# A change to a kernel

A Trainium2 kernel in raw Bass. Each change is traced through the code before it is run; then its result is given, and at the end why.

## The inputs

From the reference program:

~~~python
kernel_name = 'mk_vit_tower_postln_d1_tok_img1024_r4_1ee1a2'
~~~

The reference program's inputs, by name, type and shape:

~~~text
x: float32 [64, 3, 96, 96]
L0_tok_W: float32 [256, 768]
L0_tok_b: float32 [256]
L0_tok_cls_token: float32 [1, 1, 256]
L0_tok_pos_enc: float32 [1, 37, 256]
L0_attn_W_in: float32 [1024, 256]
L0_attn_conv_w: float32 [512, 1, 4]
L0_attn_conv_b: float32 [512]
L0_attn_W_x: float32 [33, 512]
L0_attn_W_dt: float32 [512, 1]
L0_attn_b_dt: float32 [512]
L0_attn_A_log: float32 [512, 16]
L0_attn_D_param: float32 [512]
L0_attn_W_out: float32 [256, 512]
L0_ffn_gate_w: float32 [32, 256]
L0_ffn_expert_gate: float32 [32, 128, 256]
L0_ffn_expert_up: float32 [32, 128, 256]
L0_ffn_expert_down: float32 [32, 256, 128]
L0_ffn_shared_gate_w: float32 [128, 256]
L0_ffn_shared_up_w: float32 [128, 256]
L0_ffn_shared_down_w: float32 [256, 128]
~~~

## The kernel

This version passes the check below. Parts that the changes do not touch are left out, as marked.

~~~python
from contextlib import ExitStack
import concourse.bass as bass
from concourse import mybir
F32 = mybir.dt.float32
BF16 = mybir.dt.bfloat16
I32 = mybir.dt.int32
U32 = mybir.dt.uint32
ALU = mybir.AluOpType
ACT = mybir.ActivationFunctionType
AX = mybir.AxisListType
P = 128
IMAGES, CHANNELS, SIDE, PATCH = 64, 3, 96, 16
GRID = SIDE // PATCH
PATCHES = GRID * GRID
TOKENS = PATCHES + 1
ROWS_ALL = IMAGES * TOKENS
FEATS = CHANNELS * PATCH * PATCH
DM, DI, STATES, TAPS = 256, 512, 16, 4
EXPERTS, TOPK, GROUPS, TOPG, HID = 32, 8, 8, 4, 128
PER_GROUP = EXPERTS // GROUPS
TI = 6
TILES = -(-IMAGES // TI)
N = TI * TOKENS
HALF = N // 2
NP = TI * PATCHES
KF, KM, KI = FEATS // P, DM // P, DI // P
FIRST_IMAGES = IMAGES - (TILES - 1) * TI
ROWS = 2 * STATES
SPLIT = 3 * ROWS
SPLITS = 4
BLOCKS = (ROWS_ALL * TOPK + EXPERTS * (P - 1)) // P
ROW = DM + EXPERTS
EW = 3 * DM
# ... lines 34 to 44 stand in the diff
AHEAD = XG - 3
AT_BASE, AT_ADD, AT_STATS, AT_SHIFT, AT_OUT, AT_SEND = -1, 5, 17, 23, 24, 28
LAST_ROWS = tuple((b, TOPK - 1 - j) for j in range(3) for b in range(2)) + tuple((b, k) for b in range(2) for k in (4, 3, 2, 1, 0))
LAST_HALF = 11
LOGITS = 2 * N
# ... lines 50 to 53 left out
def width(t):
    return TOKENS * images(t)
def half(t):
    return width(t) // 2
def row0(t):
    return 0 if t == 0 else FIRST_IMAGES * TOKENS + N * (t - 1)
def scatter_rows(t):
    return -(-half(t) // 16) * 16
def blocks_by(t):
    return ((row0(t) + width(t)) * TOPK + EXPERTS * (P - 1)) // P
def pieces_of(t):
    cut = half(t) // 16 * 16
    return (0, cut), (cut, half(t))
def token_rows(rows, t):
    return rows[row0(t):row0(t) + width(t), :].rearrange("(b p) d -> p b d", b=2)
# ... lines 69 to 75 stand in the diff
        def ps(name):
            return ctx.enter_context(nc.psum_tensor(name, [P, 512], F32))
        def sem(name):
            return ctx.enter_context(nc.semaphore(name))
        arena = sb("arena", [P, ARENA])
        taken = [0]
        def carve(n):
            taken[0] += n
            return arena[:, taken[0] - n:taken[0]]
        tokw = carve(KF * DM).rearrange("p (k d) -> p k d", k=KF)
        patches = carve(KF * NP)
        inw_x = carve(KM * DI).rearrange("p (k d) -> p k d", k=KM)
        diag_w = carve(KI * TAPS * P).rearrange("p (c a d) -> p c a d", c=KI, a=TAPS)
        x_d = carve(2 * N)
        xw = carve(KI * SPLIT).rearrange("p (c a r) -> p c a r", c=KI, a=3)
        dtw = carve(KI * P).rearrange("p (c d) -> p c d", c=KI)
        logs, soft, small, series = (carve(KI * N) for _ in range(4))
        x2 = [carve(KI * N) for _ in range(2)]
        delta_odd, du_odd = carve(KI * N), carve(KI * N)
        assert taken[0] <= ARENA - 10 * KI * N and ARENA - 10 * KI * N >= EARLY_EXPERTS * EW
        taken[0] = ARENA - 10 * KI * N
        at_drive = taken[0]
# ... lines 98 to 104 stand in the diff
        inw_z = sb("inw_z", [P, KM, DI])
        outw = sb("outw", [P, KI, DM])
        gatew = sb("gatew", [P, KM, EXPERTS])
        sharedw = sb("sharedw", [P, EW])
# ... lines 109 to 120 left out
        before = sb("before", [P, P])
# ... lines 122 to 124 left out
        sel = sb("sel", [SPLIT, ROWS, P], BF16)
        bias_rows = sb("bias_rows", [SPLIT, DI], BF16)
        bias_mid = sb("bias_mid", [SPLIT, DI], BF16)
        one_rows = sb("one_rows", [SPLIT, N], BF16)
# ... lines 129 to 132 left out
        mixer_own = sb("mixer_own", [P, 5, KI * N])
        z_raw, z2, gated, delta_even, du_even = (mixer_own[:, n] for n in range(5))
        delta, du = [delta_even, delta_odd], [du_even, du_odd]
        bc_rows = [sb(f"bc_rows{q}", [SPLIT, N], BF16) for q in range(2)]
        rest = sb("rest", [SPLIT, N])
# ... lines 138 to 196 left out
        assert XG * ROW + YS * DM <= 5 * KI * N
        xt = [sb(f"xt{q}", [P, DM]) for q in range(2)]
        silu_g = [sb(f"silu_g{q}", [P, HID]) for q in range(2)]
# ... lines 200 to 205 stand in the diff
        D = [ps("D0"), ps("D1")]
        F = ps("F")
        K = ps("K")
        PX, PG, PH, PY = Y, BC, D, [F, K]
        def pair(bank, t):
            return bank[:, 0:2 * width(t)].rearrange("p (c n) -> p c n", c=2)
# ... lines 212 to 241 left out
        bc_split = sem("bc_split")
        dt_taken = sem("dt_taken")
        soft_exp = sem("soft_exp")
        small_done = sem("small_done")
        series_done = sem("series_done")
        product_done = sem("product_done")
        soft_ln = sem("soft_ln")
        soft_sum = sem("soft_sum")
# ... lines 250 to 256 stand in the diff
        scan_done = sem("scan_done")
        read_done = sem("read_done")
# ... lines 259 to 278 left out
        winv_done = sem("winv_done")
# ... lines 280 to 299 left out
        scattered_last = [sem(f"scattered_last{k}") for k in range(TOPK)]
        expert_done = sem("expert_done")
# ... lines 302 to 308 stand in the diff
        gu_done = sem("gu_done")
        g_silu = sem("g_silu")
# ... lines 311 to 328 left out
        CONV_LOADS = [(inw_x, w_in_x), (convw[:], conv_w),
                      (bias, conv_b.broadcast_to([SPLIT, DI]))]
        MIXER_LOADS = [(inw_z[:], w_in_z), (alog[:], a_log), (xw_raw[:], w_x), (dpar[:], d_par), (dt_scale[:], w_dt),
                       (dt_bias[:], b_dt)]
        LATER_LOADS = [(outw[:], w_out), (gatew[:], gate_w), (sharedw[:], shared)]
# ... lines 334 to 338 left out
        FILLS = 6
        def by_pool(g):
            return g % STATES not in OWN
        def pooled(g):
            return sum(by_pool(n) for n in range(g))
        def scattered_by(t):
            return 16 * 16 * (t // 2 + 1)
        def refine(pool, h, step, done, ready):
            nc.gpsimd.tensor_scalar(var_eps[0:h], mv[0:h, :, 1], EPS, None, ALU.add).then_inc(step, 1)
            nc.gpsimd.tensor_scalar(shift[0:h], mv[0:h, :, 0], -1.0, None, ALU.mult).then_inc(step, 1)
# ... lines 349 to 351 left out
            nc.gpsimd.tensor_tensor(shift[0:h], shift[0:h], rstd[0:h], ALU.mult).then_inc(ready, 1)
# ... lines 353 to 358 left out
        def _(sp):
            sp.dma_start(tokw, w_tok).then_inc(tokw_in, 16)
            sp.dma_start(cut_patches(patches, 0), x[0][:, :, 0:PATCHES * images(0)]).then_inc(patches_in, 16)
            for to, of in EMBED_LOADS:
                sp.dma_start(to, of).then_inc(embed_in, 16)
            for to, of in CONV_LOADS:
                sp.dma_start(to, of).then_inc(conv_in, 16)
            for to, of in MIXER_LOADS:
                sp.dma_start(to, of).then_inc(mixer_in, 16)
            for to, of in LATER_LOADS:
                sp.dma_start(to, of).then_inc(later_in, 16)
            def load_patches(n):
                sp.wait_ge(tok_done, KM * n)
                sp.dma_start(cut_patches(patches, n), x[n]).then_inc(patches_in, 16)
            def send_base(t):
                sp.wait_ge(base_done, t + 1)
                for lo, hi in pieces_of(t):
                    sp.dma_start(token_rows(bases, t)[lo:hi], base[lo:hi]).then_inc(base_sent, 16)
            load_patches(1)
            load_patches(2)
            sp.wait_ge(filler_step, 1)
            whole = BLOCKS // FILLS
            for f in range(FILLS):
                lo, hi = f * whole, BLOCKS if f == FILLS - 1 else (f + 1) * whole
                sp.dma_start(pool_rows[lo * P:hi * P, :].rearrange("(b p) d -> p b d", p=P),
                             filler[:, None, :].broadcast_to([P, hi - lo, ROW])).then_inc(filled, 16)
# ... lines 385 to 389 left out
            sp.wait_ge(x_added, TILES)
            sp.wait_ge(du_done, TILES)
# ... lines 392 to 398 stand in the diff
                if t == 0:
                    sp.wait_ge(base_sent, 32 * TILES)
                if t >= TOT:
                    sp.wait_ge(out_sent[t % TOT], 32 * (t // TOT))
                for lo, hi in pieces_of(t):
                    sp.dma_start(total[t % TOT][lo:hi], token_rows(bases, t)[lo:hi]).then_inc(base_in[t % TOT], 16)
            def send(t):
                sp.wait_ge(out_done, 2 * t + 2)
                for lo, hi in pieces_of(t):
                    sp.dma_start(token_rows(out, t)[lo:hi], total[t % TOT][lo:hi]).then_inc(out_sent[t % TOT], 16)
            for b in range(BLOCKS + XG):
                if b >= XG:
                    sp.wait_ge(ys_done, b - XG + 1)
                    sp.dma_start(y_rows[(b - XG) * P:(b - XG + 1) * P, :], ys[(b - XG) % YS]).then_inc(written[(b - XG) % YS], 16)
                if b < TOPK:
                    sp.wait_ge(scattered_last[TOPK - 1 - b], 32)
                if b == TOPK:
                    send_base(TILES - 1)
                if b < BLOCKS:
                    sp.dma_start(xg[b % XG], pool_rows[b * P:(b + 1) * P, :]).then_inc(block_in[b % XG], 16)
# ... lines 419 to 427 left out
            for b in range(2):
                sp.wait_ge(out_done, 2 * last + b + 1)
                for lo, hi in pieces_of(last):
                    sp.dma_start(token_rows(out, last)[lo:hi, b], total[last % TOT][lo:hi, b]).then_inc(out_sent[last % TOT], 16)
            for q in range(YS):
                sp.wait_ge(written[q], 16 * ((BLOCKS - 1 - q) // YS + 1))
            for q in range(TOT):
                sp.wait_ge(out_sent[q], 32 * ((TILES - 1 - q) // TOT + 1 + (q == last % TOT)))
        @block.gpsimd
        def _(pool):
# ... lines 438 to 474 left out
            def allocation(t):
# ... lines 476 to 496 left out
                in_turn(nc.gpsimd.tensor_scalar(full_rows[:], had[:], float(P), None, ALU.mult))
# ... lines 498 to 500 left out
                in_turn(nc.gpsimd.tensor_tensor(in_old[0:h], in_old[0:h], both(off_diff, h), ALU.mult))
                in_turn(nc.gpsimd.tensor_tensor(slot1[0:h], rank[0:h], both(new_off, h), ALU.add))
                in_turn(nc.gpsimd.tensor_tensor(slot1[0:h], slot1[0:h], in_old[0:h], ALU.add))
                nc.gpsimd.tensor_tensor(slot1[0:h], slot1[0:h], chosen[0:h], ALU.mult).then_inc(slots_done, 1)
                assert done[0] == ALLOC * (t + 1)
                yield
            def close(t):
# ... lines 508 to 514 left out
                in_turn(nc.gpsimd.tensor_tensor(opened[:], opened[:], off_diff[:], ALU.mult))
# ... lines 516 to 525 left out
            def scatter(t, b, k, landed):
                q, r = t % 2, scatter_rows(t)
                nc.gpsimd.indirect_dma_start(
# ... lines 529 to 542 stand in the diff
                pool.wait_ge(soft_sum, n + 1)
                nc.gpsimd.tensor_tensor(cut(small, n), cut(small, n), cut(series, n), ALU.mult).then_inc(product_done, 1)
            def refine_mixed(t):
# ... lines 546 to 549 left out
            def pieces(i, s):
                t, n = i - 1, i + 1
                back, mix, front = i >= 1, 0 <= i < TILES, n < TILES
                first, second = ALLOCATE if front else ALLOCATE_LAST
                if back and mix and s == first:
                    allocating[0] = allocation(t)
                if back and mix and s in (first, second):
                    next(allocating[0])
                if i >= 2 and mix:
                    of = SCATTERS if front else SCATTERS_LAST
                    for at in range(sum(of[:s]), sum(of[:s + 1])):
                        if at == 0:
                            rows_ready(i - 2)
                        scatter(i - 2, at // TOPK, at % TOPK, scattered[i % 2])
                if back and front and s == 15:
                    close(t)
            allocating = [None]
            for i in range(-1, TILES):
                for s in range(STATES):
                    g = STATES * i + s
                    if i >= 1 and s == 5:
# ... lines 571 to 579 stand in the diff
                    pool.wait_ge(last_eps, 1)
                    nc.gpsimd.tensor_tensor(rstd[0:HALF], var_eps[0:HALF], minus_half[0:HALF], ALU.pow).then_inc(last_root, 1)
                scatter(TILES - 2, at // TOPK, at % TOPK, scattered[(TILES - 2) % 2])
# ... lines 583 to 586 left out
            def gather(t, k, b, landed):
                r = scatter_rows(t)
                nc.gpsimd.indirect_dma_start(
                    out=gat[0:r, k, b, :], out_offset=None, in_=y_rows[0:(blocks_by(t) - k) * P, :],
# ... lines 591 to 621 left out
        def _(pe):
            pe.wait_ge(tokw_in, 16)
            def project_patches(n, m):
# ... lines 625 to 629 left out
                for k in range(KF):
                    mm = nc.tensor.matmul(F[:, m * np_:(m + 1) * np_], tokw[:, k, m * P:(m + 1) * P],
                                          cut_patches(patches, n)[:, k, :], start=(k == 0), stop=(k == KF - 1))
                mm.then_inc(tok_done, 1)
            def project_x(n, b):
# ... lines 635 to 641 left out
                for c in range(2):
                    for k in range(KM):
                        at = 2 * b + c
                        mm = nc.tensor.matmul(F[:, c * w:(c + 1) * w].rearrange("p (a t) -> p a t", t=TOKENS), inw_x[:, k, at * P:(at + 1) * P],
                                              h0[n % 3][:, k, 0:images(n), :], start=(k == 0), stop=(k == KM - 1))
                mm.then_inc(x_d_done, 1)
# ... lines 648 to 663 left out
            def project_dt(n):
# ... lines 665 to 667 left out
                w = width(n)
                for c in range(KI):
                    mm = nc.tensor.matmul(F[:, 0:w], dtw[:, c, :], cut(x2[n % 2], n)[:, c, :], start=(c == 0), stop=(c == KI - 1))
                mm.then_inc(dt_done, 1)
            def project_bc(n):
                if n > 1:
                    pe.wait_ge(base_done, n - 1)
                w = width(n)
                for c in range(KI):
                    mm = nc.tensor.matmul(K[0:SPLIT, N:N + w], xw[:, c].rearrange("p a b -> p (a b)"), cut(x2[n % 2], n)[:, c, :],
                                          start=(c == 0), stop=(c == KI - 1))
                mm.then_inc(rows_done, 1)
            def project_z(n, b):
                if b == 1:
                    pe.wait_ge(z_taken, 2 * n + 1)
                else:
# ... lines 684 to 687 left out
                    pe.wait_ge(bc_split, SPLITS * n + 2)
                w = width(n)
                for c in range(2):
                    for k in range(KM):
                        at = 2 * b + c
                        mm = nc.tensor.matmul(K[:, c * w:(c + 1) * w].rearrange("p (a t) -> p a t", t=TOKENS),
                                              inw_z[:, k, at * P:(at + 1) * P], h0[n % 3][:, k, 0:images(n), :],
# ... lines 695 to 714 stand in the diff
                for c in range(KI):
                    mm = nc.tensor.matmul(Y[c // 2][:, (c % 2) * w:(c % 2 + 1) * w], diag_d[:, c, :], cut(x2[i % 2], i)[:, c, :],
                                          start=False, stop=False, skip_group_check=True)
                mm.then_inc(x_added, 1)
            def add_up(g):
                i, s = divmod(g, STATES)
                if s == 0 and i > 0:
                    pe.wait_ge(gated_done, 2 * i)
                pe.wait_ge(read_done, g + 1)
                w = 2 * width(i)
                for j in range(2):
                    mm = nc.tensor.matmul(Y[j][:, 0:w], ident[:], read[g % 3][:, j * w:(j + 1) * w], start=(s == 0),
                                          stop=(s == STATES - 1), skip_group_check=True)
                mm.then_inc(y_added, 1)
            def add_tokens(t):
# ... lines 730 to 734 left out
                for b in range(2):
                    for m in range(KM):
                        nc.tensor.matmul(K[0:h, b * DM + m * P:b * DM + (m + 1) * P],
                                         h0[t % 3][:, m, b * a:(b + 1) * a, :].rearrange("p a t -> p (a t)"), ident[:],
                                         start=True, stop=False, skip_group_check=True)
            def project_out(t, b):
                h = half(t)
                to = K[0:h, b * DM:(b + 1) * DM]
# ... lines 743 to 746 left out
                for c in range(KI):
                    mm = nc.tensor.matmul(to, cut(gated, t)[:, c, b * h:(b + 1) * h], outw[:, c, :], start=False, stop=(c == KI - 1),
                                          skip_group_check=True)
                mm.then_inc(mixed, 1)
            def turn_h1(t):
                h, w = half(t), width(t)
                pe.wait_ge(h1_done, t + 1)
                for b in range(2):
                    for m in range(KM):
                        mm = nc.tensor.transpose(K[:, m * w + b * h:m * w + (b + 1) * h], hrow[t % 2][0:h, b, m * P:(m + 1) * P],
                                                 ident[0:h, 0:h])
                mm.then_inc(h1t_done, 1)
            def route(t):
                h = half(t)
                pe.wait_ge(h1t_copied, t + 1)
                for b in range(2):
                    for k in range(KM):
                        mm = nc.tensor.matmul(K[0:h, LOGITS + b * EXPERTS:LOGITS + (b + 1) * EXPERTS], cut(h1t, t, KM)[:, k, b * h:(b + 1) * h],
                                              gatew[:, k, :], start=(k == 0), stop=(k == KM - 1))
                mm.then_inc(logits_done, 1)
            def shared_gate_up(t):
# ... lines 768 to 770 left out
                for g in range(2):
                    for k in range(KM):
                        mm = nc.tensor.matmul(K[:, g * w:(g + 1) * w], sharedw[:, k * DM + g * P:k * DM + (g + 1) * P],
                                              cut(h1t, t, KM)[:, k, :], start=(k == 0), stop=(k == KM - 1))
                mm.then_inc(shared_gu, 1)
            def shared_down(t):
                h = half(t)
                pe.wait_ge(shared_hid, t + 1)
                for b in range(2):
                    mm = nc.tensor.matmul(K[0:h, b * DM:(b + 1) * DM], hid_s[:, b * h:(b + 1) * h], sharedw[:, 2 * DM:3 * DM],
                                          start=True, stop=True)
                mm.then_inc(shared_out, 1)
# ... lines 783 to 797 left out
            def pieces(i, s):
                t, n = i - 1, i + 1
                back, mix, front = i >= 1, 0 <= i < TILES, n < TILES
                if front and s == 0:
                    convolve(n, 1)
                if i == TILES - 1 and s == 2:
                    add_x(i)
                if back and s == 0:
                    add_tokens(t)
                if back and s in (2, 3):
                    project_out(t, s - 2)
                if front and s == 4:
                    project_x(n, 1)
                if front and s == 6:
                    convolve(n, 2)
                if back and s == 6:
                    turn_h1(t)
                if back and s == 7:
                    route(t)
                    if mix:
                        shared_gate_up(t)
                if front and s == 8:
                    convolve(n, 3)
                if back and not mix and s == 8:
                    shared_gate_up(t)
                if back and mix and s == 9:
                    shared_down(t)
                if front and s == 10:
                    project_dt(n)
                if back and s == (10 if mix else 11):
                    rank_chosen(t)
                if front and s == 10:
                    project_bc(n)
                if front and s in (12, 14):
                    project_z(n, (s - 12) // 2)
                if i + 2 < TILES:
                    if s in (11, 13):
                        project_patches(i + 2, (s - 11) // 2)
                    if s == 14:
                        project_x(i + 2, 0)
                    if s == 15:
                        convolve(i + 2, 0)
                if 0 <= i < TILES - 1 and s == 13:
                    add_x(i)
# ... lines 842 to 844 left out
            project_x(0, 0)
            convolve(0, 0)
# ... lines 847 to 869 stand in the diff
                                      skip_runtime_bounds_check_because="an expert's number, 0 to 31, times its weights' size")
            def turn_x(b):
                pe.wait_ge(block_in[b % XG], 16 * (b // XG + 1))
                for k in range(KM):
                    mm = nc.tensor.transpose(PX[b % 2][:, k * P:(k + 1) * P], xg[b % XG][:, k * P:(k + 1) * P], ident[:])
                mm.then_inc(xt_done, 1)
            def gate_up(b, weights):
                pe.wait_ge(xt_copied, b + 1)
                for k in range(KM):
                    mm = nc.tensor.matmul(PG[b % 2][:, 0:DM], xt[b % 2][:, k * P:(k + 1) * P], weights[k], start=(k == 0),
                                          stop=(k == KM - 1))
                mm.then_inc(gu_done, 1)
# ... lines 882 to 892 left out
            for b in range(BLOCKS + 3):
                if b < BLOCKS:
                    turn_x(b)
                if 0 <= b - 1 < BLOCKS:
                    gate_up(b - 1, [arena[:, bass.ds(at[b - 1] + k * DM, DM)] for k in range(KM)])
# ... lines 898 to 904 left out
        def _(act):
            nc.scalar.preload_act_table_set("natural_log_exp_and_others")
            act.wait_ge(pick_step, 2)
            nc.scalar.activation(sel[:], pick[:, :, None].broadcast_to([SPLIT, ROWS, P]), ACT.Copy).then_inc(sel_done, 1)
# ... lines 909 to 912 left out
            def copy_x_d(n, b):
# ... lines 914 to 916 left out
                nc.scalar.activation(x_d[:, 0:2 * width(n)], F[:, 0:2 * width(n)], ACT.Copy).then_inc(x_d_copied, 1)
            def take_conv(n):
                act.wait_ge(conv_done, KI * n + 2)
                if n > 1:
                    act.wait_ge(x_added, n - 1)
                    act.wait_ge(du_done, n - 1)
                nc.scalar.activation(cut(x2[n % 2], n)[:, 0:2, :], pair(F, n), ACT.Copy).then_inc(conv_taken, 1)
# ... lines 924 to 928 left out
            def take_z(n, b):
# ... lines 930 to 932 left out
                nc.scalar.activation(cut(z_raw, n)[:, 2 * b:2 * b + 2, :], pair(K, n), ACT.Copy).then_inc(z_taken, 1)
# ... lines 934 to 938 left out
            def take_dt(n, c):
                if c == 0:
                    act.wait_ge(dt_done, n + 1)
                    if n > 0:
                        act.wait_ge(du_done, n)
                nc.scalar.activation(cut(soft, n)[:, c, :], F[:, 0:width(n)], ACT.Abs, scale=dt_scale[:, c:c + 1], bias=dt_bias[:, c:c + 1])
                last = nc.scalar.activation(cut(delta[n % 2], n)[:, c, :], F[:, 0:width(n)], ACT.Relu, scale=dt_scale[:, c:c + 1],
# ... lines 946 to 948 left out
            def split(n, part):
                w, at, rows = width(n), SPLITS * n, bc_rows[n % 2]
# ... lines 951 to 962 stand in the diff
            def softplus_series(n):
                act.wait_ge(small_done, n + 1)
                nc.scalar.activation(cut(series, n), cut(small, n), ACT.Identity, scale=-0.5, bias=one_col[:]).then_inc(series_done, 1)
            def softplus_ln(n):
                act.wait_ge(soft_exp, n + 1)
# ... lines 968 to 979 stand in the diff
                    act.wait_ge(scan_done, 2 * (g - 1) + b + 1)
                elif b == 0:
# ... lines 982 to 984 left out
                w = width(i)
# ... lines 986 to 991 left out
            def normalise(t):
# ... lines 993 to 996 left out
                elif t == 0:
                    act.wait_ge(cleared, CLEARED)
                for b in range(2):
                    last = nc.scalar.activation(hrow[q][0:h, b, 0:DM], K[0:h, b * DM:(b + 1) * DM], ACT.Identity,
                                                scale=rstd[0:h, b:b + 1], bias=shift[0:h, b:b + 1])
                last.then_inc(h1_done, 1)
            def copy_h1t(t):
# ... lines 1004 to 1006 left out
                nc.scalar.activation(cut(h1t, t, KM), pair(K, t), ACT.Copy).then_inc(h1t_copied, 1)
# ... lines 1008 to 1018 left out
            def shared_gate(t):
# ... lines 1020 to 1022 left out
                nc.scalar.activation(silu_s[:, 0:width(t)], K[:, 0:width(t)], ACT.Silu).then_inc(shared_silu, 1)
            def take_ranks(t):
# ... lines 1025 to 1031 left out
                nc.scalar.activation(count[:], K[:, 2 * EXPERTS:3 * EXPERTS], ACT.Copy).then_inc(rank_taken, 1)
            def slot_numbers(t):
# ... lines 1034 to 1037 left out
                elif t == 0:
                    act.wait_ge(ints_step, 9)
                nc.scalar.activation(slot_of[t % 2][0:h], slot8[0:h], ACT.Copy).then_inc(slot_ready, 1)
                nc.scalar.activation(slot_all[0:h, t], slot8[0:h], ACT.Copy).then_inc(all_slots, 1)
            def weights(t):
                h = half(t)
                act.wait_ge(winv_done, t + 1)
                for b in range(2):
                    last = nc.scalar.activation(hrow[t % 2][0:h, b, DM:ROW], wsel[0:h, b, :], ACT.Copy, scale=winv[0:h, b:b + 1])
                last.then_inc(weights_done, 1)
            def pieces(i, s):
                t, n = i - 1, i + 1
                back, mix, front = i >= 1, 0 <= i < TILES, n < TILES
                if i >= 2 and mix and s == 1:
                    slot_numbers(i - 2)
                if front and s == 1:
                    take_conv(n)
                if front and s == 5:
                    copy_x_d(n, 1)
                if back and s == 5:
                    normalise(t)
                if back and s == 6:
                    copy_h1t(t)
                if back and s == 7:
                    logit_exp(t)
                if back and s == (8 if mix else 9):
                    shared_gate(t)
                if front and s == 8:
                    silu_conv(n)
                if mix and s == 8:
                    silu_z(i)
                if mix and s == 8:
# ... lines 1070 to 1085 stand in the diff
                    copy_x_d(i + 2, 0)
# ... lines 1087 to 1094 stand in the diff
            copy_x_d(0, 0)
# ... lines 1096 to 1109 stand in the diff
                return nc.values_load(at_column[0:1, b:b + 1], engines=[mybir.EngineType.Activation], min_val=0, max_val=EXPERTS - 1,
                                      skip_runtime_bounds_check_because="an expert's number, 0 to 31")
            def copy_x(b):
                act.wait_ge(xt_done, b + 1)
                nc.scalar.activation(xt[b % 2][:], PX[b % 2][:, 0:DM], ACT.Copy).then_inc(xt_copied, 1)
# ... lines 1115 to 1117 left out
            def weigh(b, column):
# ... lines 1119 to 1121 left out
                nc.scalar.activation(ys[b % YS], PY[b % 2][:, 0:DM], ACT.Copy,
# ... lines 1123 to 1143 left out
        def _(dve):
# ... lines 1145 to 1186 left out
            def set_up_mixer():
# ... lines 1188 to 1192 left out
                for c in range(KI):
                    nc.vector.tensor_scalar(diag_d[:, c, :], ident[:], dpar[:, c:c + 1], None, ALU.mult)
                dve.wait_ge(aexp_done, 2)
                nc.vector.tensor_scalar(aneg[:].rearrange("p s c -> p c s"), aexp[:].rearrange("p (c s) -> p c s", c=KI),
                                        -1.0, None, ALU.mult).then_inc(mixer_setup, 1)
            def split(n, part):
                w, at = width(n), SPLITS * n
                rows, bank = bc_rows[n % 2], K[:, N:2 * N]
                if part == 0:
                    dve.wait_ge(bc_split, at + 1)
                    nc.vector.tensor_tensor(rest[:, 0:w], bank[0:SPLIT, 0:w], rows[:, 0:w], ALU.subtract).then_inc(bc_split, 1)
                    return
                dve.wait_ge(bc_split, at + 3)
                nc.vector.tensor_tensor(rows[2 * ROWS:SPLIT, 0:w], rest[2 * ROWS:SPLIT, 0:w], mid[2 * ROWS:SPLIT, 0:w],
                                        ALU.subtract).then_inc(bc_split, 1)
            def softplus_small(n):
                dve.wait_ge(soft_exp, n + 1)
                nc.vector.tensor_scalar(cut(small, n), cut(soft, n), SMALL, None, ALU.min).then_inc(small_done, 1)
            def softplus_large(n):
                dve.wait_ge(small_done, n + 1)
                dve.wait_ge(soft_ln, n + 1)
                nc.vector.scalar_tensor_tensor(cut(soft, n), cut(logs, n), ln_small[:], cut(delta[n % 2], n), ALU.max,
                                               ALU.add).then_inc(soft_sum, 1)
            def softplus_sum(n):
                dve.wait_ge(soft_sum, n + 1)
# ... lines 1218 to 1220 left out
            def delta_x(n):
                dve.wait_ge(delta_done, n + 1)
                dve.wait_ge(x2_done, 2 * n + 2)
# ... lines 1224 to 1234 stand in the diff
                lo, hi = 2 * b * width(i), 2 * (b + 1) * width(i)
                dve.wait_ge(decay_done, 2 * g + b + 1)
                if b == 0:
                    if by_pool(g):
                        dve.wait_ge(drive_done, pooled(g + 1))
                    else:
                        dve.wait_ge(own_drive, g + 1 - pooled(g + 1))
                nc.vector.tensor_tensor_scan(state[g % 2][:, lo:hi], D[b][:, 0:hi - lo], drive[g % DRIVES][:, lo:hi], 0.0, ALU.mult,
                                             ALU.add).then_inc(scan_done, 1)
# ... lines 1244 to 1257 stand in the diff
                dve.wait_ge(y_added, STATES * (t + 1))
                if t > 0:
                    dve.wait_ge(mixed, 2 * t)
                for b in range(2):
                    nc.vector.tensor_tensor(cut(gated, t)[:, 2 * b:2 * b + 2, :], pair(Y[b], t), cut(z2, t)[:, 2 * b:2 * b + 2, :],
                                            ALU.mult).then_inc(gated_done, 1)
            def moments(t):
# ... lines 1265 to 1268 left out
                for b in range(2):
                    nc.vector.bn_stats(stats[0:h, b, :], K[0:h, b * DM:(b + 1) * DM]).then_inc(stats_done, 1)
# ... lines 1271 to 1277 left out
            def last_shift(t):
                h = half(t)
                dve.wait_ge(last_root, 1)
                nc.vector.scalar_tensor_tensor(shift[0:h], mv[0:h, :, 0], -1.0, rstd[0:h], ALU.mult, ALU.mult).then_inc(rstd_done, 1)
            def shared_expert(t):
                w = width(t)
# ... lines 1284 to 1286 left out
                nc.vector.tensor_tensor(hid_s[:, 0:w], silu_s[:, 0:w], K[:, w:2 * w], ALU.mult).then_inc(shared_hid, 1)
# ... lines 1288 to 1294 left out
            def router(t):
# ... lines 1296 to 1318 left out
                yield
                in_turn(nc.vector.tensor_tensor(
                    masked[0:h].rearrange("p b (g e) -> p b g e", g=GROUPS), score[0:h].rearrange("p b (g e) -> p b g e", g=GROUPS),
                    gmask[0:h, :, :, None].broadcast_to([h, 2, GROUPS, PER_GROUP]), ALU.mult))
# ... lines 1323 to 1326 left out
                for b in range(2):
                    hold()
# ... lines 1329 to 1335 stand in the diff
                in_turn(nc.vector.tensor_reduce(wsum[0:h], wsel[0:h], AX.X, ALU.add))
                in_turn(nc.vector.tensor_scalar(wsum[0:h], wsum[0:h], 1e-12, None, ALU.max))
                nc.vector.reciprocal(winv[0:h], wsum[0:h]).then_inc(winv_done, 1)
                assert done[0] == ROUTE * (t + 1), done
                yield
# ... lines 1341 to 1345 left out
            def prepare_last(t):
                has, are, end = nblocks[(t + 1) % 2], seen[(t + 1) % 2], ends[(t + 1) % 2]
                nc.vector.tensor_scalar(seen_part[:], are[:], 63.25, 1.0 / P, ALU.add, ALU.mult)
                in_last_turn(nc.vector.scalar_tensor_tensor(opened[:], fresh[:], 0.0, off_diff[:], ALU.is_gt, ALU.mult))
                nc.vector.scalar_tensor_tensor(full_rows[:], has[:], float(P), are[:], ALU.mult, ALU.subtract)
# ... lines 1351 to 1354 left out
            def allocate_last(t):
# ... lines 1356 to 1359 left out
                in_last_turn(nc.vector.scalar_tensor_tensor(new_int[:], bank[:, 2 * EXPERTS:3 * EXPERTS], 1.0 / P, seen_part[:],
                                                            ALU.mult, ALU.add))
                in_last_turn(nc.vector.tensor_tensor(fresh[:], new_int[:], had[:], ALU.subtract))
                nc.vector.tensor_tensor(in_old[0:h], ranks, both(full_rows, h), ALU.is_lt)
                in_last_turn(nc.vector.tensor_tensor_scan(end[:], ones[:, 0:EXPERTS], fresh[:], last[:, EXPERTS - 1:EXPERTS], ALU.mult, ALU.add))
                in_last_turn(nc.vector.tensor_tensor(new_off[:], end[:], new_int[:], ALU.subtract))
                in_last_turn(nc.vector.scalar_tensor_tensor(new_off[:], new_off[:], float(P), were[:], ALU.mult, ALU.add))
# ... lines 1367 to 1370 left out
                nc.vector.tensor_tensor(slot1[0:h], slot1[0:h], chosen[0:h], ALU.mult).then_inc(slots_done, 1)
            def add_blocks(t, g):
                dve.wait_ge(alloc_step, ALLOC * t + 5)
                dve.wait_ge(decay_done, 2 * g + 1)
                nc.vector.tensor_tensor_scan(ends[(t + 1) % 2][:], D[0][:, 0:1].broadcast_to([P, EXPERTS]), fresh[:],
# ... lines 1376 to 1393 left out
            def pieces(i, s):
                t, n = i - 1, i + 1
                back, mix, front = i >= 1, 0 <= i < TILES, n < TILES
                if back and s == 0:
                    gate(t)
                if i >= 2 and mix and s == 0:
                    slots(i - 2)
                if i == TILES - 1 and s == 15:
# ... lines 1402 to 1408 stand in the diff
                if i == TILES and s == 1:
                    prepare_last(t - 1)
                if i == TILES and s == 5:
                    last_shift(t)
                if back and mix and s == 9:
                    residual(t)
                if front and s == 11:
                    split(n, 0)
                if i + 2 < TILES and s == 13 and mix:
                    tokens(i + 2)
                if front and s == 14:
                    softplus_sum(n)
                    delta_x(n)
                    if not mix:
                        tokens(n + 1)
                if i == TILES and s == 11:
                    allocate_last(t)
                    slots(t)
                    close_last(t)
# ... lines 1428 to 1457 left out
            nc.vector.tensor_scalar(at_weight[:], F[0:1, 0:2 * P], float(EW), None, ALU.mult).then_inc(table_ready, 1)
            nc.vector.tensor_copy(at_column[:], F[0:1, 0:2 * P]).then_inc(table_ready, 1)
            residual(TILES - 1)
            def hidden(b):
                dve.wait_ge(g_silu, b + 1)
                nc.vector.tensor_tensor(hid[b % 2][:], silu_g[b % 2][:], PG[b % 2][:, HID:2 * HID], ALU.mult).then_inc(hid_done, 1)
# ... lines 1464 to 1466 left out
            def add_rows(t, k):
# ... lines 1468 to 1473 left out
                nc.vector.tensor_tensor(total[t % TOT][0:h], total[t % TOT][0:h], gat[0:h, k], ALU.add).then_inc(summed, 1)
            def add_last_rows(at):
# ... lines 1476 to 1486 left out
                nc.vector.tensor_tensor(total[t % TOT][0:h, b], total[t % TOT][0:h, b], gat[0:h, k, b], ALU.add).then_inc(summed, 1)
# ... lines 1488 to 1529 left out
def kernel(**inputs):
# ... lines 1531 to 1543 left out
    def expert(gate, up, down):
# ... lines 1545 to 1547 left out
        return _np.concatenate([gu, down.transpose(2, 0, 1)], axis=2).reshape(P, e * EW)
    w_in = rows(a["L0_attn_W_in"].T)
    given = {
# ... lines 1551 to 1565 left out
        "gate_w": rows(a["L0_ffn_gate_w"].T),
        "experts": expert(a["L0_ffn_expert_gate"], a["L0_ffn_expert_up"], a["L0_ffn_expert_down"]),
        "shared": expert(*(a[f"L0_ffn_shared_{n}_w"][None] for n in ("gate", "up", "down"))),
    }
    nc = _bacc.Bacc("TRN2", target_bir_lowering=False, num_devices=1)
    arrays, args = {}, []
    for name, v in given.items():
        v = _np.ascontiguousarray(v)
        arrays[f"in_{name}_dram"] = v
        args.append(nc.dram_tensor(f"in_{name}_dram", v.shape, _mybir.dt.from_np(v.dtype), kind="ExternalInput").ap())
    args.append(nc.dram_tensor("out_dram", (ROWS_ALL, DM), _mybir.dt.float32, kind="ExternalOutput").ap())
# ... lines 1577 to 1582 stand in the diff
~~~

## The check

Each version is built for the chip and then run in the instruction-level simulator with its race detector on. The run must end, and the outputs must be finite and agree with the reference within bounds. A version can fail by a data race, a semaphore race, a deadlock, NaN or inf, wrong values, a read of memory that it has not written, or a refusal by the build. The simulator fills memory that was never written with NaN and refuses most reads of bytes that still belong to an earlier tile. The race detector takes semaphore waits and drains, with what follows from them, as order. Queue order serves between TensorE's matmuls and transposes, except in the row-tile case below; on another engine it does not order a compute instruction's write after an earlier compute instruction's read, whatever the distance. It also counts as data races, when nothing orders them, two engines on one PSUM bank and 32-partition quadrant, reads included; two matmuls from different row tiles of one tiling mode into one bank and quadrant; and two Pool instructions in which different Q7 cores both read or both write the same 16 partitions, the cores being counted from each operand's start partition. A wait on an engine's compute instruction covers its earlier compute instructions. Most reads of SBUF or PSUM bytes last written under another tensor's name are refused, padding included.

## Change 1, to the kernel above

~~~diff
--- before.py
+++ after.py
@@ -34,11 +34,12 @@
 ARENA = EXPERTS * EW
 EARLY_EXPERTS = 20
 XG, YS, TOT = 8, 6, 3
-DRIVES, B_ROWS = 4, 4
+DRIVES = 4
 OWN = (0,)
 ALLOCATE, ALLOCATE_LAST = (12, 14), (11, 13)
 EARLY_SCATTERS = 6
-B_FIRST = (1, 8, 9, 10, 11, 12, 13, 14)
+B_PARTS = (0, 4, 8, 16)
+HELD = (9, 12, 13)
 SCATTERS = (0, 0, 1, 1, 1, 0, 1, 1, 2, 3, 2, 2, 1, 1, 0, 0)
 SCATTERS_LAST = (0, 0, 2, 2, 1, 1, 1, 2, 2, 1, 2, 1, 1, 0, 0, 0)
 MAGIC = float(2 ** 23)
@@ -69,7 +70,7 @@
 def cut(buf, t, c=KI):
     return buf[:, 0:c * width(t)].rearrange("p (c n) -> p c n", c=c)
 def build(nc, x, w_tok, b_tok, cls_tok, pos, w_in_x, w_in_z, conv_w, conv_b, w_x, w_dt, b_dt, a_log, d_par, w_out,
-          gate_w, experts, shared, out, pool_rows, y_rows, bases):
+          gate_w, experts, shared, out, pool_rows, y_rows, bases, b_all):
     with ExitStack() as ctx:
         def sb(name, shape, dt=F32):
             return ctx.enter_context(nc.sbuf_tensor(name, shape, dt))
@@ -98,7 +99,6 @@
         drive = [carve(KI * N) for _ in range(DRIVES)]
         state = [carve(KI * N) for _ in range(2)]
         read = [carve(KI * N) for _ in range(3)]
-        b_row = [carve(N) for _ in range(B_ROWS)]
         assert taken[0] <= ARENA
         at_bias = at_drive + 2 * KI * N
         bias, bias_rest = (arena[0:SPLIT, at_bias + q * DI:at_bias + (q + 1) * DI] for q in range(2))
@@ -200,6 +200,8 @@
         hid = [sb(f"hid{q}", [P, HID]) for q in range(2)]
         hidt = [sb(f"hidt{q}", [P, HID]) for q in range(2)]
         gat = sb("gat", [P, TOPK, 2, DM])
+        b_row = gat[:].rearrange("p k b d -> p (k b d)")[:, 0:STATES * N].rearrange("p (s n) -> p s n", s=STATES)
+        b_flat = sb("b_flat", [STATES, N])
         total = [sb(f"total{q}", [P, 2, DM]) for q in range(TOT)]
         Y = [ps("Y0"), ps("Y1")]
         BC = [ps("BC0"), ps("BC1")]
@@ -250,7 +252,9 @@
         delta_done = sem("delta_done")
         du_done = sem("du_done")
         bc_done = sem("bc_done")
-        b_copied = sem("b_copied")
+        b_taken = sem("b_taken")
+        b_sent = sem("b_sent")
+        b_in = [sem(f"b_in{q}") for q in range(2)]
         decay_done = sem("decay_done")
         drive_done = sem("drive_done")
         own_drive = sem("own_drive")
@@ -302,7 +306,6 @@
         table_done = sem("table_done")
         table_ready = sem("table_ready")
         experts_in = sem("experts_in")
-        rest_experts_in = sem("rest_experts_in")
         block_in = [sem(f"block_in{q}") for q in range(XG)]
         xt_done = sem("xt_done")
         xt_copied = sem("xt_copied")
@@ -392,7 +395,7 @@
             sp.wait_ge(scan_done, 2 * STATES * (TILES - 1))
             sp.dma_start(arena[:, 0:EARLY_EXPERTS * EW], experts[:, 0:EARLY_EXPERTS * EW]).then_inc(experts_in, 16)
             sp.wait_ge(y_added, STATES * TILES)
-            sp.dma_start(arena[:, EARLY_EXPERTS * EW:], experts[:, EARLY_EXPERTS * EW:]).then_inc(rest_experts_in, 16)
+            sp.dma_start(arena[:, EARLY_EXPERTS * EW:], experts[:, EARLY_EXPERTS * EW:]).then_inc(experts_in, 16)
             sp.wait_ge(scattered[TILES % 2], scattered_by(TILES - 2))
             sp.wait_ge(scattered[(TILES - 1) % 2], scattered_by(TILES - 3))
             def load_base(t):
@@ -529,14 +532,24 @@
                     out=pool_rows, out_offset=bass.IndirectOffsetOnAxis(ap=slot_of[q][0:r, b, k:k + 1], axis=0),
                     in_=hrow[q][0:r, b, :], in_offset=None).then_inc(landed, 16)
             def drives(g):
-                i = g // STATES
-                pool.wait_ge(b_copied, pooled(g + 1))
-                if g % STATES == 1:
+                i, s = divmod(g, STATES)
+                if s == 1:
                     pool.wait_ge(du_done, i + 1)
+                for q in range(2):
+                    if s == max(B_PARTS[q], 1):
+                        pool.wait_ge(b_in[q], 16 * (i + 1))
+                if s == 2:
+                    pool.wait_ge(own_drive, i + 1)
+                if s == 11 and i >= 1:
+                    pool.wait_ge(winv_done, i)
+                if s == 14 and i + 1 < TILES:
+                    pool.wait_ge(small_done, i + 2)
+                if s == 15 and i + 1 < TILES:
+                    pool.wait_ge(soft_sum, i + 2)
                 if g >= DRIVES:
                     pool.wait_ge(scan_done, 2 * (g - DRIVES + 1))
                 nc.gpsimd.tensor_tensor(cut(drive[g % DRIVES], i), cut(du[i % 2], i),
-                                        b_row[pooled(g) % B_ROWS][:, None, 0:width(i)].broadcast_to([P, KI, width(i)]), ALU.mult
+                                        b_row[:, s:s + 1, 0:width(i)].broadcast_to([P, KI, width(i)]), ALU.mult
                                         ).then_inc(drive_done, 1)
             def multiply_series(n):
                 pool.wait_ge(series_done, n + 1)
@@ -571,9 +584,12 @@
                         refine_mixed(i - 1)
                     if i + 1 < TILES and s == 14:
                         multiply_series(i + 1)
+                    if s in HELD:
+                        pieces(i, s)
                     if 0 <= g + 2 < STATES * TILES and by_pool(g + 2):
                         drives(g + 2)
-                    pieces(i, s)
+                    if s not in HELD:
+                        pieces(i, s)
             rows_ready(TILES - 2)
             for at in range(2 * TOPK):
                 if at == EARLY_SCATTERS:
@@ -695,20 +711,17 @@
                                               start=(k == 0), stop=(k == KM - 1))
                 mm.then_inc(z_done, 1)
             def spread(g):
-                if (g + 1) % STATES == 0 and g + 1 < STATES * TILES:
-                    pe.wait_ge(bc_split, SPLITS * ((g + 1) // STATES + 1))
-                    if g < 0:
+                i, s = divmod(g, STATES)
+                if s == 0:
+                    pe.wait_ge(bc_split, SPLITS * (i + 1))
+                    if g == 0:
                         pe.wait_ge(sel_done, 1)
-                if g == 1:
-                    pe.wait_ge(own_drive, 1)
-                if g >= 2:
-                    pe.wait_ge(read_done, g - 1)
-                for j, state_ in ((0, g + 1), (1, g)):
-                    if 0 <= state_ < STATES * TILES:
-                        i, s = divmod(state_, STATES)
-                        w = width(i)
-                        mm = nc.tensor.matmul(BC[g % 2][:, j * N:j * N + w], sel[:, STATES * j + s, :], bc_rows[i % 2][:, 0:w],
-                                              start=True, stop=True)
+                if g >= 4:
+                    pe.wait_ge(read_done, g - 2)
+                w = width(i)
+                for j in range(2):
+                    mm = nc.tensor.matmul(BC[g // 2 % 2][:, j * N:j * N + w], sel[:, STATES + s + j, :], bc_rows[i % 2][:, 0:w],
+                                          start=True, stop=True)
                 mm.then_inc(bc_done, 1)
             def add_x(i):
                 w = width(i)
@@ -847,23 +860,20 @@
             for i in range(-1, TILES + 1):
                 for s in range(STATES):
                     g = STATES * i + s
-                    if g == -2:
-                        spread(0)
                     pieces(i, s)
-                    if -1 <= g + 2 < STATES * TILES and g != -2:
-                        spread(g + 2)
                     if 0 <= i < TILES:
                         if s == 1:
                             add_up(g - 1)
                         if s > 0:
                             add_up(g)
+                    if g % 2 == 1 and 0 <= g + 3 < STATES * TILES:
+                        spread(g + 3)
             pe.wait_ge(expert_done, 2)
             for j in range(2):
                 mm = nc.tensor.matmul(F[0:1, j * P:(j + 1) * P], block_expert[:, j:j + 1], ident[:], start=True, stop=True)
             mm.then_inc(table_done, 1)
             shared_down(TILES - 1)
-            pe.wait_ge(experts_in, 16)
-            pe.wait_ge(rest_experts_in, 16)
+            pe.wait_ge(experts_in, 32)
             pe.wait_ge(table_ready, 2)
             def weight_at(b):
                 return nc.values_load(at_weight[0:1, b:b + 1], engines=[mybir.EngineType.PE], min_val=0, max_val=(EXPERTS - 1) * EW,
@@ -951,12 +961,27 @@
                 if part == 0:
                     act.wait_ge(rows_done, n + 1)
                     if n > 1:
-                        act.wait_ge(bc_done, STATES * (n - 1) + 1)
+                        act.wait_ge(bc_done, STATES // 2 * (n - 1))
+                    if n > 0:
+                        act.wait_ge(b_sent, 16 * n)
+                    nc.scalar.activation(b_flat[:, 0:w], K[0:STATES, N:N + w], ACT.Copy).then_inc(b_taken, 1)
                     nc.scalar.activation(rows[:, 0:w], K[0:SPLIT, N:N + w], ACT.Copy).then_inc(bc_split, 1)
                     return
                 act.wait_ge(bc_split, at + 2)
                 nc.scalar.activation(mid[:, 0:w], rest[:, 0:w], ACT.Copy)
                 nc.scalar.activation(rows[ROWS:2 * ROWS, 0:w], rest[ROWS:2 * ROWS, 0:w], ACT.Copy).then_inc(bc_split, 1)
+            def send_b(n):
+                act.wait_ge(b_taken, n + 1)
+                if n > 0:
+                    act.wait_ge(b_in[1], 16 * n)
+                nc.scalar.dma_start(b_all[:, 0:width(n)], b_flat[:, 0:width(n)]).then_inc(b_sent, 16)
+            def load_b(n, q):
+                w, lo, hi = width(n), B_PARTS[q], B_PARTS[q + 1]
+                act.wait_ge(b_sent, 16 * (n + 1))
+                if n > 0:
+                    act.wait_ge(drive_done, pooled(STATES * (n - 1) + hi))
+                    act.wait_ge(own_drive, n)
+                nc.scalar.dma_start(b_row[:, lo:hi, 0:w], b_all[None, lo:hi, 0:w].broadcast_to([P, hi - lo, w])).then_inc(b_in[q], 16)
             def softplus_exp(n):
                 act.wait_ge(dt_taken, n + 1)
                 nc.scalar.activation(cut(soft, n), cut(soft, n), ACT.Exp, scale=-1.0).then_inc(soft_exp, 1)
@@ -968,12 +993,6 @@
                 if n > 0:
                     act.wait_ge(soft_sum, n)
                 nc.scalar.activation(cut(logs, n), cut(soft, n), ACT.Ln, bias=one_col[:]).then_inc(soft_ln, 1)
-            def copy_b(g):
-                w = width(g // STATES)
-                act.wait_ge(bc_done, g + 1)
-                if pooled(g) >= B_ROWS:
-                    act.wait_ge(drive_done, pooled(g) - B_ROWS + 1)
-                nc.scalar.activation(b_row[pooled(g) % B_ROWS][:, 0:w], BC[(g - 1) % 2][:, 0:w], ACT.Copy).then_inc(b_copied, 1)
             def decays(g, b):
                 i, s = divmod(g, STATES)
                 if g >= 1:
@@ -1070,16 +1089,19 @@
                     nc.scalar.preload_act_table_set("natural_log_exp_and_others")
                 if front and s == 10:
                     for c in range(KI):
-                        if c == KI - 1 and mix:
-                            copy_b(STATES * i + s + 3)
                         take_dt(n, c)
                 if back and mix and s == 10:
                     take_ranks(t)
                 if front and s == 10:
                     split(n, 0)
+                if front and s == 10:
+                    send_b(n)
                 if front and s == 11:
                     split(n, 1)
                     softplus_exp(n)
+                    load_b(n, 0)
+                if front and s == 15:
+                    load_b(n, 1)
                 if front and s == 14:
                     take_z(n, 1)
                 if i + 2 < TILES and s == 14:
@@ -1087,8 +1109,6 @@
                 if back and s == (13 if front else 11):
                     weights(t)
                 if front and s == 12:
-                    if mix:
-                        copy_b(STATES * i + s + 3)
                     softplus_ln(n)
                     softplus_series(n)
                     take_z(n, 0)
@@ -1096,14 +1116,9 @@
             for i in range(-1, TILES + 1):
                 for s in range(STATES):
                     g = STATES * i + s
-                    pooled_next = 0 <= g + 2 < STATES * TILES and by_pool(g + 2)
-                    if pooled_next and s in B_FIRST and not (s in (11, 13) and i + 1 < TILES):
-                        copy_b(g + 2)
                     for b in range(2):
                         if 0 <= g + 1 < STATES * TILES:
                             decays(g + 1, b)
-                        if b == 0 and pooled_next and s not in B_FIRST:
-                            copy_b(g + 2)
                     pieces(i, s)
             act.wait_ge(table_ready, 2)
             def column_at(b):
@@ -1224,11 +1239,10 @@
                 nc.vector.tensor_tensor(cut(du[n % 2], n), cut(x2[n % 2], n), cut(delta[n % 2], n), ALU.mult).then_inc(du_done, 1)
             def drives(g):
                 i = g // STATES
-                dve.wait_ge(bc_done, g + 1)
-                if g % STATES == 0:
-                    dve.wait_ge(du_done, i + 1)
+                dve.wait_ge(b_in[0], 16 * (i + 1))
+                dve.wait_ge(du_done, i + 1)
                 nc.vector.tensor_tensor(cut(drive[g % DRIVES], i), cut(du[i % 2], i),
-                                        BC[(g - 1) % 2][:, None, 0:width(i)].broadcast_to([P, KI, width(i)]), ALU.mult
+                                        b_row[:, 0:1, 0:width(i)].broadcast_to([P, KI, width(i)]), ALU.mult
                                         ).then_inc(own_drive, 1)
             def scan(g, b):
                 i, s = divmod(g, STATES)
@@ -1244,14 +1258,11 @@
             def reads(g):
                 i, s = divmod(g, STATES)
                 dve.wait_ge(scan_done, 2 * g + 2)
-                if g + 1 == STATES * TILES:
-                    dve.wait_ge(bc_done, g + 2)
-                elif by_pool(g + 1):
-                    dve.wait_ge(b_copied, pooled(g + 2))
+                dve.wait_ge(bc_done, g // 2 + 1)
                 if g >= 3 and s < 4:
                     dve.wait_ge(y_added, g - 2)
                 nc.vector.tensor_tensor(cut(read[g % 3], i), cut(state[g % 2], i),
-                                        BC[g % 2][:, None, N:N + width(i)].broadcast_to([P, KI, width(i)]),
+                                        BC[g // 2 % 2][:, None, g % 2 * N:g % 2 * N + width(i)].broadcast_to([P, KI, width(i)]),
                                         ALU.mult).then_inc(read_done, 1)
             def gate(t):
                 dve.wait_ge(z2_done, t + 1)
@@ -1329,7 +1340,6 @@
                     last = nc.vector.match_replace(eleft[0:h, b, :], etop[0:h, b, :], masked[0:h, b, :], -1.0)
                 in_turn(last)
                 nc.vector.tensor_scalar(chosen[0:h], eleft[0:h], -1.0, None, ALU.is_equal).then_inc(chosen_done, 1)
-                yield
                 if t > 0:
                     dve.wait_ge(weights_done, t)
                 in_turn(nc.vector.scalar_tensor_tensor(wsel[0:h], eleft[0:h], -1.0, masked[0:h], ALU.is_equal, ALU.mult))
@@ -1402,7 +1412,7 @@
                     slots(i - 1)
                 if back and s == 4:
                     moments(t)
-                if back and s in (8, 9, 10):
+                if back and s in (8, 9):
                     if s == 8:
                         routing[0] = router(t)
                     next(routing[0])
@@ -1577,6 +1587,7 @@
     args.append(nc.dram_tensor("pool_dram", ((BLOCKS + 32) * P, ROW), _mybir.dt.float32, kind="Internal").ap())
     args.append(nc.dram_tensor("y_dram", (BLOCKS * P, DM), _mybir.dt.float32, kind="Internal").ap())
     args.append(nc.dram_tensor("base_dram", (ROWS_ALL, DM), _mybir.dt.float32, kind="Internal").ap())
+    args.append(nc.dram_tensor("b_dram", (STATES, N), _mybir.dt.float32, kind="Internal").ap())
     build(nc, *args)
     r = _run(nc, [arrays], core_ids=[0])
     return _np.ascontiguousarray(r.results[0]["out_dram"].reshape(IMAGES, TOKENS, DM))
~~~

### Trace

1. Hunks in order.
- Constants: `B_ROWS` and `B_FIRST` go; `B_PARTS = (0, 4, 8, 16)` and `HELD` come.
- `build` and the argument list gain `b_all`, DRAM [16, N].
- `b_row` leaves the arena and becomes a view of `gat`, [P, 16, 222]; `b_flat` is new, [16, 222].
- Semaphores: `b_copied` becomes `b_taken`, `b_sent`, `b_in[0..1]`; `rest_experts_in` merges into `experts_in`.
- Pool `drives` has new waits and reads `b_row[:, s:s+1]`; `pieces` and `drives` swap order for s in `HELD`.
- PE `spread` writes two C rows per call, into `BC[g // 2 % 2]`; its calls move.
- ACT: `split`, new `send_b` and `load_b`, `copy_b` removed.
- DVE: `drives` and `reads` change operands and waits; the router loses one `yield` and one `next`.

2. View sizes. `gat` is 8 * 2 * 256 = 4096 floats per partition; `STATES * N` = 16 * 222 = 3552, so the view fits. The view stays under the name `gat`. `b_flat` costs 888 bytes per partition. The total cannot be formed from the printed lines.

3. The C rows. `sel[:, STATES + s + j, :]` with even s up to 14 and j up to 1 gives indices 16 to 31, inside `ROWS` = 32. The old code used `STATES * j + s`, so C for state s sat at 16 + s. `reads(g)` takes columns `g % 2 * N`, matching `j * N`. The last column is 444 of 512, one bank.

4. `bc_done` counts. Calls happen at odd g with g + 3 in range: g = -3 gives spread(0), g = -1 spread(2), g = 1 spread(4). The call for state g is number g/2 + 1, and `reads(g)` waits `g // 2 + 1`: reads 0 and 1 need 1, reads 2 and 3 need 2. At the end, total states are 176 (11 tiles); read 175 needs 88, and spread(174) is the 88th.

5. BC reuse. Does spread(4) overwrite bank 0 too early? It waits `read_done` >= 2, reads 0 and 1. Spread(174) waits 172, covering reads 170 and 171, the last users of its bank. No same-bank PE and DVE overlap results. It comes after `add_up(g - 3)`, which already waited the same count, so no cycle appears.

6. `bc_rows` reuse. `split(n, 0)` waits `bc_done` >= 8 * (n - 1): for n = 2 this is 8, exactly tile 0's spreads. spread(0) waits `bc_split` 4 at s = 13, where the old code put the same wait in spread(15) of the previous tile.

7. B path, first leg. `b_flat[:, 0:w]` takes `K[0:STATES, N:N + w]` after `rows_done`; partitions 0 to 15 hold B. `send_b` waits `b_taken`, then copies to `b_all`. The next `b_flat` write waits `b_sent` 16 * n. `load_b` waits `b_sent` 16 * (n + 1), the full count, as the Trainium skill's DMA page requires of a DMA that reads what another wrote.

8. B path, second leg. `w, lo, hi = width(n), B_PARTS[q], B_PARTS[q + 1]`. The calls are `load_b(n, 0)` at s = 11 and `load_b(n, 1)` at s = 15, and no third is added. With `B_PARTS = (0, 4, 8, 16)`, q = 0 gives lo, hi = 0, 4 and q = 1 gives 4, 8. A part 8 to 16 would need q = 2, but `b_in` has `range(2)` semaphores. So each tile fills `b_row[:, 0:8]` only. Question: does anything else write `b_row[:, 8:16]` before its read?

9. Those rows are flat columns 1776 to 3551 of `gat`. The printed writer of `gat` is `gather`, in the closing phase after the mixer loop. All removed `copy_b` writes targeted the old buffer, and the diff adds no other writer. A clear of `gat` in an unseen set-up line cannot be excluded, though the old code's gather filled `gat[0:r]` before use, with r at least `half(t)`.

10. The reader. Pool `drives(8)` is called at g = 6. Its part waits are at `s == max(B_PARTS[q], 1)`: s = 1 for `b_in[0]`, s = 4 for `b_in[1]`. At s = 8 there is no part wait. It waits `scan_done` 2 * (8 - 4 + 1) = 10 and then reads `b_row[:, 8:9, 0:width(0)]`. `by_pool(8)` is true since `OWN = (0,)`. The bytes were never written. States 9 to 15 do the same.

11. Does the run get that far? Tile 0: `b_in[0]` 16 comes from the load at i = -1, s = 11; `b_in[1]` 16 at i = -1, s = 15. Neither load waits on a drive for n = 0. `drives(2)` waits `own_drive` 1, which DVE supplies after `b_in[0]` and `du_done` 1. Nothing printed there closes a cycle.

12. Is a race met before state 8? `load_b(0, ...)` writes fresh bytes; the Pool's and DVE's first reads wait on `b_in`. For later tiles, `send_b(n)` waits only `b_in[1]`; does `load_b(n - 1, 0)` still read `b_all`? ACT by s = 10 has waited `scan_done` in `decays`, which follows drives that waited `b_in[0]`. Ordered. `load_b(n, 1)` waits `drive_done` through state 7 and `own_drive` n before overwriting.

13. Remaining places. `drives` at s = 11 waits `winv_done` i; the router now finishes by its second `next` at s = 9, with two yields for two calls. The waits at s = 14 and 15 need `small_done` and `soft_sum` of tile i + 1; the lines placing those DVE calls are left out. `experts_in` 32 is met only when both 16-counts land. The late gathers into `gat` follow `y_added`, hence all drives, through the expert phase's waits.

14. Weighing. Every schedule reaches Pool `drives(8)` of tile 0 with `b_row[:, 8]` unfilled, because three intervals are defined while two are loaded. The read of never-written SBUF is expected first. If the run let it pass, its NaN would spread through the scan (E); an unseen clear would make it wrong values (F). The unseen placement of DVE's softplus calls leaves a smaller chance of a hang, at a later state than this read.

Verdict before the run: it reads memory that it has not written, or goes out of bounds (chance of passing: 3 in 100).

### Result

The version failed with a data race.

~~~text
RaceCondition: Single-core race (core 0)
WRITE(arena) without proper synchronization with prior op READ(arena) which is PE instruction #93, but this WRITE is only synchronized with PE instructions through #92.
Prior Instruction I-3235 :  PE Matmult wait:S[read_done]>=3 out=[dt.float32@Y0_set:[[512, 128], [1, 296]]] in=[dt.float32@arena_set+22800:[[24576, 128], [1, 296]], dt.float32@ident_set:[[128, 128], [1, 128]]] start_tensor_calc=False stop_tensor_calc=False tile_size=(128, 128) tile_position=(0, 0) 
Current Instruction I-15357 : DVE TensorTensor wait:S[bc_done]>=3 out=[dt.float32@arena_set+22800:[[24576, 128], [1, 592]]] in=[dt.float32@arena_set+20136:[[24576, 128], [1, 592]], dt.float32@BC0_set+222:[[512, 128], [0, 4], [1, 148]]] op=AluOpType.mult  update:S[read_done]++1
~~~

## Trying a fix

The message's write is `reads(5)`: `bc_done` 3 is 5 // 2 + 1, and offset 22800 is `read[2]`. Its prior read is `add_up(2)`, which waits `read_done` 3. The new `bc_done` wait reaches `spread(4)`, issued after `add_up(1)` but before `add_up(2)`. The old `b_copied` wait reached past `add_up(g - 3)`; the change dropped it, while the `y_added` wait stayed limited to `s < 4`. By the `bc_done` wait alone, every odd state from 5 on is one `add_up` short. A repair must order `reads(g)` after `add_up(g - 3)`: `y_added` at `g - 2` for every state, leaving the paired spreads as they are. Separately, steps 8 and 10 hold: two loads cover only states 0 to 7, because `B_PARTS` names three intervals for two semaphores. Ending the second interval at 16 fills the rest.

~~~diff
--- before.py
+++ after.py
@@ -39,5 +39,5 @@
 ALLOCATE, ALLOCATE_LAST = (12, 14), (11, 13)
 EARLY_SCATTERS = 6
-B_PARTS = (0, 4, 8, 16)
+B_PARTS = (0, 4, 16)
 HELD = (9, 12, 13)
 SCATTERS = (0, 0, 1, 1, 1, 0, 1, 1, 2, 3, 2, 2, 1, 1, 0, 0)
@@ -1260,5 +1260,5 @@
                 dve.wait_ge(scan_done, 2 * g + 2)
                 dve.wait_ge(bc_done, g // 2 + 1)
-                if g >= 3 and s < 4:
+                if g >= 3:
                     dve.wait_ge(y_added, g - 2)
                 nc.vector.tensor_tensor(cut(read[g % 3], i), cut(state[g % 2], i),
~~~

`y_added` at `g - 2` covers the last reader of `read[g % 3]`, and `add_up(g - 3)` needs only `read_done` `g - 2`, so no cycle appears. `load_b(n, 1)` now fills states 4 to 15 and waits for all drives of the previous tile; the last of them needs `scan_done` through state 11 and `soft_sum`, both fed before ACT reaches s = 15. The remaining risk is another order that `b_copied` carried into left-out lines, or a hang around the softplus waits. Chance of passing: 77 in 100.

The patched version passed the check.

The run confirms that the two edits together pass; neither was run alone, and the patched version was not run on a chip. The `y_added` wait cures the race. For even states it adds order that `bc_done` already gave. "needs only `read_done`" is false: at s = 0 `add_up` also waits `gated_done` when i > 0. That `soft_sum` is fed in time was guessed from left-out lines.

## Why change 1 failed

An overwrite of a rotating slot that another engine reads needs a wait that covers the slot's last reader; a wait for the readiness of another operand gives that only by accident of issue order. This follows from the check's rule that semaphore waits are the order between engines.

Before the change, for s from 4 to 14, `copy_b(g + 1)` waited `bc_done` >= g + 2, the old `spread(g)`, issued after `add_up(g - 3)`. The overview in the Trainium skill calls unsynchronised access to the same memory by independent engines a real hazard. A chip could overwrite `read[2]` before PE has read it (not run).

The trace in hindsight. No step visited the write side of `read[g % 3]`. Step 4 checked `bc_done` only as readiness of the C rows, and step 5 only the reuse of BC. The `reads` hunk removes `dve.wait_ge(b_copied, pooled(g + 2))`; what that wait also ordered was never listed. Step 12 asked whether a race is met before state 8 but looked only at the B buffers.

Steps 8 to 10 found a separate fault, states 8 to 15 left unloaded. The patched version does not have it, since `B_PARTS = (0, 4, 16)` makes the two loads cover all 16 states. No run shows its own failure.

Step 14 ranked that read first by assuming nothing failed before it. Pool `drives(8)` waits `scan_done` 10 and `reads(5)` waits 12, but neither wait orders the two instructions, so these counts did not settle which check would report first.

To carry over. When a per-state handshake is replaced by one that covers two states, list every buffer the removed wait also protected, and recompute for odd and even g which earlier reader of each rotating slot the new wait covers.
